# A change to a kernel

A Trainium2 kernel in raw Bass. Each change is traced through the code before it is run; then its result is given, and at the end why.

## The inputs

From the reference program:

~~~python
kernel_name = 'mk_perceiver_d2_seqx_r4_5b85a5'
~~~

The reference program's inputs, by name, type and shape:

~~~text
x: float32 [64, 64, 256]
ctx_1024: float32 [64, 256, 256]
mask_BxS2_ik0: int32 [64, 256]
L0_xattn_Wq: float32 [256, 256]
L0_xattn_bq: float32 [256]
L0_xattn_Wk: float32 [256, 256]
L0_xattn_bk: float32 [256]
L0_xattn_Wv: float32 [256, 256]
L0_xattn_bv: float32 [256]
L0_xattn_Wo: float32 [256, 256]
L0_xattn_bo: float32 [256]
L0_attn_context: float32 [2, 512, 192]
L0_attn_Wq: float32 [256, 1024]
L0_attn_Wk: float32 [192, 1024]
L0_attn_Wv: float32 [192, 1024]
L0_attn_Wout: float32 [1024, 256]
L0_attn_bout: float32 [256]
L0_ffn_ew: float32 [6, 3]
L0_ffn_act_w: float32 [6]
L0_ffn_We: float32 [20, 256, 256]
L0_ffn_be: float32 [20, 256]
L0_ffn_Wq: float32 [6, 256, 256]
L0_ffn_Wk: float32 [6, 256, 256]
L0_ffn_Wv: float32 [6, 256, 256]
L0_ffn_Wo: float32 [6, 256, 256]
L0_ffn_ln_g: float32 [256]
L0_ffn_ln_b: float32 [256]
L1_attn_A: float32 [16]
L1_attn_W_b: float32 [16, 256]
L1_attn_b_b: float32 [16]
L1_attn_W_c: float32 [256, 16]
L1_attn_b_c: float32 [256]
L1_attn_D: float32 [256]
L1_attn_W_t: float32 [1, 256]
L1_attn_b_t: float32 [1]
L1_attn_W_o: float32 [256, 256]
L1_attn_b_o: float32 [256]
L1_ffn_W_fc: float32 [1024, 256]
L1_ffn_b_fc: float32 [1024]
L1_ffn_A_fc: float32 [16, 256]
L1_ffn_B_fc: float32 [1024, 16]
L1_ffn_W_proj: float32 [256, 1024]
L1_ffn_b_proj: float32 [256]
L1_ffn_A_proj: float32 [16, 1024]
L1_ffn_B_proj: float32 [256, 16]
~~~

## The kernel

This version passes the check below. Parts that the changes do not touch are left out, as marked.

~~~python
from contextlib import ExitStack
import concourse.bass as bass
from concourse import mybir
F32 = mybir.dt.float32
I32 = mybir.dt.int32
ALU = mybir.AluOpType
ACT = mybir.ActivationFunctionType
AX = mybir.AxisListType
RMAX = bass.bass_isa.ReduceOp.max
P = 128
B, S, D = 64, 64, 256
TOK = B * S
# ... lines 13 to 16 left out
NBLK = TOK // BLK
# ... lines 18 to 117 left out
def pairs(eng, step, peel=True):
    step(0, 0, True, False)
    step(1, 1, False, False)
    with eng.Fori(1, NBLK // 2 - 1) as i:
        for j in range(2):
            step(i * 2 + j, j, False, False)
    step(NBLK - 2, 0, False, False)
    step(NBLK - 1, 1, False, True)
def block_rows(x):
    return x.rearrange("(s p) d -> p s d", p=P)
class FfnWeights:
# ... lines 129 to 231 left out
    def vector_quantise(self, dve, bank, m):
# ... lines 233 to 238 left out
        dve.reciprocal(self.inv_scale[:, one], self.scale[:, one]).then_inc(self.quant_step, 1)
# ... lines 240 to 301 left out
class WideFront:
# ... lines 303 to 386 left out
        of = (self.c_sb, self.w_v_all, self.w_k_all, self.w_q_all)[m]
# ... lines 388 to 399 left out
    def vector_scales(self, dve, bank):
# ... lines 401 to 403 left out
        dve.reciprocal(self.down[:, :], self.up[:, :]).then_inc(self.scale_step, 1)
# ... lines 405 to 423 left out
        for at, of in ((0, self.K_AT), (1, self.V_AT)):
# ... lines 425 to 427 left out
        for at, of in ((0, self.K_AT), (1, self.V_AT)):
# ... lines 429 to 474 left out
class ContextFront:
    NBUF = 8
    EVEN = {0: (0, 0, 0), 2: (0, 1, 0), 4: (0, 0, 4), 6: (0, 1, 4)}
    ODD = {1: (1, 0), 3: (0, 2), 5: (1, 2), 7: (1, 4)}
    def __init__(self, mem, x_in, ctx_even, ctx_odd):
# ... lines 480 to 486 left out
        self.x_loaded = [mem.sem(f"x_loaded{i}") for i in range(self.NBUF)]
        self.ctx_loaded = [mem.sem(f"ctx_loaded{i}") for i in range(self.NBUF)]
# ... lines 489 to 507 left out
def stage_masked_attention(nc, mem, const, front, common, x_in, ctx_in, mask_in, W_turned, b_columns, b_o):
    HEADS, DIM = 16, 16
    HALF_HEADS = P // DIM
    PAIRS = HEADS // 2
    KT = CTX // P
    UNITS = TOK // P
    STEPS = PAIRS
    PER_BATCH = STEPS // 2
    ROW, ROWS = 4, 2 * DIM
    GROUPS = 2 * DH
# ... lines 518 to 552 left out
    row_sum = mem.sb("row_sum", [P, 2, PAIRS])
    inv_sum = mem.sb("inv_sum", [P, 2, PAIRS])
# ... lines 555 to 587 left out
    exp_done = mem.sem("exp_done")
# ... lines 589 to 592 left out
    inv_ready = mem.sem("inv_ready")
# ... lines 594 to 597 left out
    y_ready = mem.sem("y_ready")
# ... lines 599 to 601 left out
    def units(eng, body):
        body(0, 0, True, False)
        body(1, 1, False, False)
        with eng.Fori(1, UNITS // 2 - 1) as i:
            for k in range(2):
                body(i * 2 + k, k, False, False)
        body(UNITS - 2, 0, False, False)
        body(UNITS - 1, 1, False, True)
# ... lines 610 to 615 left out
    def has_second(u):
        return not isinstance(u, int) or u + 2 < UNITS
# ... lines 618 to 620 left out
    def _(sp):
# ... lines 622 to 639 left out
        units(sp, load_unit)
    @block.gpsimd
    def _(pool):
# ... lines 643 to 666 left out
        def scale_probs(u, t):
            b, s = t // PER_BATCH, t % PER_BATCH
            pool.wait_ge(inv_ready, u * STEPS + t + 1)
            two = slice(s * 2, s * 2 + 2)
            pool.tensor_tensor(prob[:, b, two, :], prob[:, b, two, :], inv_sum[:, b, two].unsqueeze(2).to_broadcast([P, 2, CTX]), ALU.mult)\
# ... lines 672 to 706 left out
        units(pool, body)
    @block.tensor
    def _(pe):
# ... lines 710 to 737 left out
        def project_v(v_, b, behind_output):
            pe.wait_ge(k_copied, v_ * 2 + 2)
            if behind_output is not None:
                pe.wait_ge(y_ready, behind_output)
# ... lines 742 to 777 left out
        def attend(u, k, j):
            b, hf = j // DH, j % DH
            pe.wait_ge(turn_copied, u * STEPS + 2 * j + 2)
            if j == 0:
                pe.wait_ge(v_copied, u * 2 + 2)
            if hf == 0 and (b == 1 or positive(u)):
                pe.wait_ge(o_picked, u * 4 + b * 2)
            for kt in range(KT):
                for r in range(ROW):
                    p = hf * ROW + r
                    mm = pe.matmul(heads[r * ROWS:(r + 1) * ROWS, hf * P:(hf + 1) * P], v[:, k, b * KT + kt, p * ROWS:(p + 1) * ROWS],
                                   probT[:, b * PER_BATCH + p // 2, p % 2, kt, :], start=(kt == 0), stop=(kt == KT - 1))
            mm.then_inc(heads_ready, 1)
        def attend_batch(u, k, b):
            for j in range(b * DH, (b + 1) * DH):
                attend(u, k, j)
        def body(u, k, first, last):
# ... lines 795 to 801 left out
            if last:
                pe.wait_ge(v_copied, UNITS * 2)
# ... lines 804 to 844 left out
        units(pe, body)
        attend_batch(UNITS - 1, 1, 1)
        pe.wait_ge(y_ready, UNITS - 1)
        project_o(UNITS - 1, 1)
    @block.scalar
    def _(act):
# ... lines 851 to 876 left out
        def exp(u, t):
            b, s = t // PER_BATCH, t % PER_BATCH
            act.wait_ge(min_found, u * STEPS + t + 1)
            for i in range(2):
                p = s * 2 + i
                ins = act.activation(prob[:, b, p, :], prob[:, b, p, :], ACT.Exp, bias=row_min[:, b, p:p + 1], scale=-1.0,
                                     accum_out=row_sum[:, b, p:p + 1])
            ins.then_inc(exp_done, 1)
# ... lines 885 to 889 left out
        def body(u, k, first, last):
# ... lines 891 to 906 left out
            if last:
                act.wait_ge(ctx_split, UNITS)
# ... lines 909 to 936 left out
        units(act, body)
    @block.vector
    def _(dve):
# ... lines 940 to 997 left out
        def invert(u, t):
            b, s = t // PER_BATCH, t % PER_BATCH
            two = slice(s * 2, s * 2 + 2)
            dve.wait_ge(exp_done, u * STEPS + t + 1)
            dve.reciprocal(inv_sum[:, b, two], row_sum[:, b, two]).then_inc(inv_ready, 1)
        def finish(u, k):
            dve.wait_ge(bias_added, u + 1)
            dve.wait_ge(y_mm, u + 2)
            dve.tensor_tensor(x_of(u), ring[0][:, 0:D], x_of(u), ALU.add).then_inc(y_ready, 1)
        def body(u, k, first, last):
# ... lines 1008 to 1010 left out
            invert(u, 2)
# ... lines 1012 to 1017 left out
            invert(u, 3)
# ... lines 1019 to 1024 left out
            invert(u, 4)
# ... lines 1026 to 1029 left out
            invert(u, 5)
# ... lines 1031 to 1035 left out
            invert(u, 6)
            if not last:
                k_lo(u + 1, 1 - k, 1)
            invert(u, 7)
            if last:
                dve.wait_ge(y_ready, SUB)
                front.vector_stats(dve, 0)
            pick(u, k, 0)
            if not first:
                finish(u - 1, 1 - k)
# ... lines 1046 to 1050 left out
            if not last:
                find_min(u + 1, 1 - k, 1)
                invert(u + 1, 0)
                find_min(u + 1, 1 - k, 2)
                find_min(u + 1, 1 - k, 3)
                invert(u + 1, 1)
# ... lines 1057 to 1082 left out
        invert(0, 0)
        find_min(0, 0, 2)
        find_min(0, 0, 3)
        invert(0, 1)
        units(dve, body)
        pick(UNITS - 1, 1, 1)
        finish(UNITS - 1, 1)
def stage_wide_attention(nc, mem, const, front, cell_front, x_out):
    CD, KEYS, HEADS, DIM = front.CD, front.KEYS, front.HEADS, front.DIM
    KB, CP, CT = front.KB, front.CP, front.CT
    HALF = BLK // 2
    UNITS = HEADS * NBLK
# ... lines 1095 to 1126 left out
    row_sum = mem.sb("row_sum", [P, 2, SUB])
    inv_sum = mem.sb("inv_sum", [P, 2, SUB])
# ... lines 1129 to 1148 left out
    exp_done = mem.sem("exp_done")
    inv_ready = mem.sem("inv_ready")
# ... lines 1151 to 1156 left out
    y_ready = mem.sem("y_ready")
# ... lines 1158 to 1198 left out
    def _(sp):
# ... lines 1200 to 1207 left out
        def unit(pair, par, n, u_par, edge):
# ... lines 1209 to 1219 left out
            if h == HEADS - 1 and n >= 2:
                store(n - 2, y_stored)
        def store(n, stored):
            sp.wait_ge(y_added, n * 2 + ((HEADS - 1) * NBLK + 1) * 2)
            sp.dma_start(block_rows(x_out[n * BLK:(n + 1) * BLK, :]), x_all[:, n * SUB:(n + 1) * SUB, :]).then_inc(stored, 16)
# ... lines 1225 to 1228 left out
        for n in (NBLK - 2, NBLK - 1):
            store(n, cell_front.x_stored)
    @block.gpsimd
    def _(pool):
# ... lines 1233 to 1252 left out
        with pool.Fori(NBLK, UNITS) as u:
# ... lines 1254 to 1256 left out
    def _(pe):
# ... lines 1258 to 1283 left out
        def attend(u, u_par, hf, par, part):
            if part == 0:
                for s in range(2):
                    for a in (HI, LO):
                        pe.wait_ge(turned[a][hf * 2 + s], u * 16 + 16)
                if not isinstance(u, int) or u >= 1:
                    pe.wait_ge(o_lo, u * 2 - 1 + hf)
            for k in range(KB // 2):
                kb = part * (KB // 2) + k
                for i, (a, b) in enumerate(PASSES):
                    mm = pe.matmul(pv_banks[hf][:, :], v[:, par, a, kb, :], probT[:, u_par, hf, :, b, kb, :],
                                   start=(kb == 0 and i == 0), stop=(kb == KB - 1 and i == 2))
            if part == 1:
                mm.then_inc(pv_ready, 1)
        def project_out(half, hf, par):
# ... lines 1299 to 1303 left out
            mm.then_inc(y_ready, 1)
# ... lines 1305 to 1308 left out
        def unit(pair, par, n, u_par, edge):
# ... lines 1310 to 1314 left out
            for s in range(SUB):
# ... lines 1316 to 1321 left out
                if s < 2 or edge != "last":
                    pe.wait_ge(exp_done, g + s + 1)
# ... lines 1324 to 1337 left out
                if s == 3:
                    attend(u, u_par, 0, par, 0)
                elif edge != "first":
                    hf, part = (s + 1) // 2, (s + 1) % 2
                    attend(u - 1, 1 - u_par, hf, before, part)
# ... lines 1343 to 1374 left out
        for hf, part in ((0, 1), (1, 0), (1, 1)):
            attend(UNITS - 1, 1, hf, 1, part)
        for hf in range(2):
            half = UNITS * 2 - 2 + hf
# ... lines 1379 to 1381 left out
    def _(act):
# ... lines 1383 to 1401 left out
        def exp(u, u_par, s):
# ... lines 1403 to 1406 left out
            act.activation(prob[:, s % 2, :], score[:, s % 2, :], ACT.Exp, bias=neg_max[:, s % 2:s % 2 + 1], scale=s_up[:, 0:1],
                           accum_out=row_sum[:, u_par, s:s + 1]).then_inc(exp_done, 1)
        def take_leading(u, s):
            g = u * SUB + s
            act.wait_ge(exp_done, g + 1)
# ... lines 1412 to 1463 left out
        for hf in range(2):
            output_hi(UNITS * 2 - 2 + hf, hf)
    @block.vector
    def _(dve):
# ... lines 1468 to 1484 left out
        def add_output(half, hf, n, u_par):
            dve.wait_ge(y_ready, half + 1)
            for s in range(hf * 2, hf * 2 + 2):
                x = x_all[:, rows(n * SUB + s, 1), :].rearrange("p s d -> p (s d)")
                ins = dve.scalar_tensor_tensor(x, misc_ps[:, s % 2 * D:(s % 2 + 1) * D], inv_sum[:, u_par, s:s + 1], x, ALU.mult, ALU.add)
# ... lines 1490 to 1496 left out
        def invert_sum(u, u_par, s):
            dve.wait_ge(exp_done, u * SUB + s + 1)
            dve.reciprocal(inv_sum[:, u_par, s:s + 1], row_sum[:, u_par, s:s + 1]).then_inc(inv_ready, 1)
# ... lines 1500 to 1554 left out
        for hf in range(2):
            output_lo(UNITS * 2 - 2 + hf, hf)
            add_output(UNITS * 2 - 2 + hf, hf, NBLK - 1, 1)
def stage_cell(nc, mem, const, front, ahead, x_in, W_own, ln_g, ln_b, x_out):
    HEADS = 8
    DIM = D // HEADS
    ROW = HEADS // DH
    GROUPS = SUB * DH
# ... lines 1563 to 1596 left out
    row_sum = mem.sb("row_sum", [P, ROW, GROUPS])
    inv_sum = mem.sb("inv_sum", [P, ROW, GROUPS])
# ... lines 1599 to 1619 left out
    proj_ready = mem.sem("proj_ready")
# ... lines 1621 to 1628 left out
    exp_done = mem.sem("exp_done")
    summed = mem.sem("summed")
    inv_ready = mem.sem("inv_ready")
# ... lines 1632 to 1634 left out
    y_ready = mem.sem("y_ready")
    y_stored = ahead.x_stored
    block = mem.block()
    W_LOADS = 3
    PAIRS = 3 * NODES
    RAW_EDGE, RAW_W = 0, MAT
    last_node = kT
    STORED = 16 * NODES // 2
    raw_places, RAW = front.raw_places, front.RAW
    def raw(n, at):
        return raw_places[n % RAW][:, at:at + MAT].rearrange("p (h o) -> p h o", h=DH)
    def made_of(c):
        return w_stage[:, FUSED_AT:SET] if c % 2 == 0 else odd_fused
    def weight(part, at, ih, cols):
        return w_set[:, part, at + ih * D + cols.start:at + ih * D + cols.stop]
    def half(h):
        return slice(h * P, (h + 1) * P)
    def fused_at(f):
        return FUSED_AT + f * MAT
    def set_number(i, c):
        return i * NODES + c + 1
    EARLY = ROW // 2
    RING_SLOT, RING_LAST, RING_END, RING_AHEAD = 6, 8, 6, 2 * DH + EARLY
    LATE_AT, EARLY_AT, Q_AT = 0, ROW - EARLY, ROW
    PROJ_SLOT, PROJ_LAST, PROJ_AHEAD = 4, 6, 2 * 6
    RING_ROUND = (2 * NODES - 2) * RING_SLOT + 2 * RING_LAST
    PROJ_ROUND = (2 * NODES - 2) * PROJ_SLOT + 2 * PROJ_LAST
    assert RING_ROUND % 2 == 0 and RING_AHEAD % 2 == 0
    def ring_at(i, c, X):
        return i * RING_ROUND + RING_AHEAD + (2 * c + X) * RING_SLOT + (X * (RING_LAST - RING_SLOT) if c == NODES - 1 else 0)
    def ring_end_at(i, X):
        return i * RING_ROUND + RING_AHEAD + (2 * NODES - 2) * RING_SLOT + X * RING_END
    def output_at(X, final):
        return EARLY_AT if final and X == 1 else Q_AT
    def proj_at(i, c, X):
        return i * PROJ_ROUND + PROJ_AHEAD + (2 * c + X) * PROJ_SLOT + (X * (PROJ_LAST - PROJ_SLOT) if c == NODES - 1 else 0)
    def attention(i, c, X):
        return i * (2 * NODES) + 2 * c + X
    def node_at(i, c, X):
        return (i * (2 * NODES - 2) + 2 * c + X) * DH
    def rounds(eng, body):
        body(0, False)
        with eng.Fori(1, ITER - 1) as i:
            body(i, False)
        body(ITER - 1, True)
    def slots():
        for c in range(NODES):
            for X in range(2):
                yield c, X
    @block.sync
    def _(sp):
        def store_set(c):
            sp.wait_ge(staged, c + 1)
            sp.dma_start(set_dram[(c - 1) % NODES], made_of(c)).then_inc(stage_stored[c % 2], 16)
        sp.dma_start(x_ln[:, :, :], block_rows(x_in[0:BLK, :])).then_inc(x_loaded, 16)
        sp.dma_start(g_row[:, :], ln_g.partition_broadcast(P)).then_inc(rows_loaded, 16)
        sp.dma_start(b_row[:, :], ln_b.partition_broadcast(P)).then_inc(rows_loaded, 16)
        sp.wait_ge(front.x_stored, 32)
        for n in range(RAW, PAIRS):
            sp.wait_ge(fused_ready, n - RAW + 1)
            front.load_pair(sp, n)
            if (n - RAW) % 3 == 2:
                store_set((n - RAW) // 3)
        for c in range((PAIRS - RAW) // 3, NODES):
            store_set(c)
        sp.wait_ge(norm.xn_ready, 1)
        sp.dma_start(x_ln[:, :, :], block_rows(x_in[BLK:2 * BLK, :])).then_inc(x_loaded, 16)
        def body(i, last):
            for X in range(2):
                if not isinstance(i, int) or i >= 1:
                    sp.wait_ge(y_stored[X], i * 16)
                elif X == 0:
                    sp.wait_ge(stage_stored[1], STORED)
                sp.dma_start(x_res[:, X], block_rows(x_in[rows((i * 2 + X) * BLK, BLK), :])).then_inc(res_loaded[X], 16)
            if not last:
                for X in range(2):
                    sp.wait_ge(norm.xn_ready, (i + 1) * 2 + X)
                    sp.dma_start(x_ln[:, :, :], block_rows(x_in[rows(((i + 1) * 2 + X) * BLK, BLK), :])).then_inc(x_loaded, 16)
        rounds(sp, body)
        i = ITER - 1
        sp.wait_ge(proj_ready, proj_at(i, 3, 0) + PROJ_SLOT)
        for k in range(ahead.NBUF):
            ahead.load_rows(sp, k, k)
        for k in (0, 2, 3):
            ahead.load_context(sp, k // 2, k)
        sp.wait_ge(proj_ready, proj_at(i, 3, 1) + PROJ_SLOT)
        for k in (1, 5):
            ahead.load_context(sp, k // 2, k)
        sp.wait_ge(acc_ready, (attention(i, 4, 1) + 1) * DH)
        for k in (4, 6, 7):
            ahead.load_context(sp, k // 2, k)
    @block.gpsimd
    def _(pool):
        for X in range(2):
            norm.gpsimd_rstd(pool, X)
        def split_fused(number):
            pool.wait_ge(set_hi, number * 2 + 2)
            pool.tensor_tensor(w_set[:, LO, FUSED_AT:SET], w_stage[:, FUSED_AT:SET], w_set[:, HI, FUSED_AT:SET].bitcast(F32), ALU.subtract)\
                .then_inc(fused_lo, 1)
        def body(i, last):
            for c in range(NODES):
                if not (last and c == NODES - 1):
                    split_fused(set_number(i, c))
                if c in (3, 4) and not last:
                    norm.gpsimd_rstd(pool, (i + 1) * 2 + c - 3)
            for X in range(2):
                last_norm.gpsimd_rstd(pool, i * 2 + X)
        rounds(pool, body)
    @block.tensor
    def _(pe):
        pe.wait_ge(w_loaded, 16 * W_LOADS)
        for n in range(PAIRS):
            e = edge[n // 3][n % 3]
            pe.wait_ge(raw_loaded[n % RAW], 16 * (n // RAW + 1))
            for oh in range(DH):
                at = n * DH + oh
                for mh in range(DH):
                    mm = pe.matmul(bias_bank[:, at:at + 1], raw(n, RAW_W)[:, mh, oh * P:(oh + 1) * P], be[:, mh, e:e + 1],
                                   start=(mh == 0), stop=(mh == DH - 1))
            if n >= ROW:
                pe.wait_ge(fused_done, n - ROW + 1)
            for ih in range(DH):
                for mh in range(DH):
                    mm = pe.matmul(score[n % ROW][:, ih * D:(ih + 1) * D], raw(n, RAW_EDGE)[:, mh, ih * P:(ih + 1) * P],
                                   raw(n, RAW_W)[:, mh, :], start=(mh == 0), stop=(mh == DH - 1))
            mm.then_inc(fused_ready, 1)
        pe.wait_ge(fused_done, 3 * NODES)
        pe.wait_ge(biases_done, 1)
        def ring_bank(use, n):
            if not isinstance(use, int) or use >= 2:
                pe.wait_ge(ring_copied, use - 1)
            return ring[n % 2]
        def turn_input(blk, X, banks=score):
            pe.wait_ge(norm.xn_ready, blk + 1)
            for h in range(DH):
                for s in range(SUB):
                    mm = pe.transpose(banks[h][:, s * P:(s + 1) * P], xn[:, X, s, h * P:(h + 1) * P], ident[:, :])
                mm.then_inc(proj_ready, 1)
        def scores_free(a, banks=ROW):
            if not isinstance(a, int) or a >= 1:
                pe.wait_ge(subtracted, (a - 1) * ROW + banks)
        def project_rows(dst, f, oh, src):
            for j, (a, b) in enumerate(PASSES):
                for ih in range(DH):
                    mm = pe.matmul(dst[:, :], weight(a, fused_at(f), ih, half(oh)), src[:, b, ih, :],
                                   start=(j == 0 and ih == 0), stop=(j == 2 and ih == DH - 1))
            return mm
        def project_k(c, X, halves=range(DH)):
            k_src = node[:, X, :, place(source[c][1])]
            for oh in halves:
                project_rows(score[oh], 1, oh, k_src).then_inc(proj_ready, 1)
        def project_q(use, n, c, X):
            q_src = node[:, X, :, place(source[c][0])]
            for oh in range(DH):
                project_rows(ring_bank(use + oh, n + oh), 0, oh, q_src).then_inc(ring_ready, 1)
        def project_v(c, X):
            v_src = node[:, X, :, place(source[c][2])]
            for pair in range(SUB // 2):
                for s in range(2):
                    for j, (a, b) in enumerate(PASSES):
                        for ih in range(DH):
                            mm = pe.matmul(score[2 + pair][:, s * D:(s + 1) * D], v_src[:, a, ih, half(2 * pair + s)],
                                           weight(b, fused_at(2), ih, slice(0, D)),
                                           start=(j == 0 and ih == 0), stop=(j == 2 and ih == DH - 1))
                mm.then_inc(proj_ready, 1)
        def scores(use, proj):
            pe.wait_ge(proj_copied, proj)
            for hf in range(DH):
                pe.wait_ge(ring_copied, use + hf + 1)
# ... lines 1804 to 1839 left out
        def attend(X):
            for s in range(SUB):
                for b in range(2):
                    tok = slice(s * P + b * S, s * P + (b + 1) * S)
                    for hf in range(DH):
                        keys = slice(hf * S, (hf + 1) * S)
                        for r in range(ROW):
                            mm = pe.matmul(ring[hf][r * DIM:(r + 1) * DIM, tok], v[keys, X, s, b, r * DIM:(r + 1) * DIM],
                                           probT[keys, r, tok], start=True, stop=True)
                        if s == SUB - 1 and b == 1:
                            mm.then_inc(attended, 1)
# ... lines 1851 to 1883 left out
        def body(i, last):
            for c, X in slots():
# ... lines 1886 to 1892 left out
                attend(X)
# ... lines 1894 to 1899 left out
                elif c < NODES - 1:
# ... lines 1901 to 1915 left out
                    scores(use + Q_AT, proj_at(i, c, X) + PROJ_SLOT)
                else:
# ... lines 1918 to 1926 left out
                    pe.wait_ge(proj_copied, proj_at(i, c, X) + DH)
# ... lines 1928 to 1930 left out
                    scores(use + Q_AT + DH, proj_at(i, c, X) + PROJ_LAST)
        rounds(pe, body)
    @block.scalar
    def _(act):
# ... lines 1935 to 1950 left out
        def copy_input(proj, X, banks=score):
            for h in range(DH):
                act.wait_ge(proj_ready, proj + h + 1)
                act.activation(node[:, X, HI, place(-1), h, :], banks[h][:, :], ACT.Copy).then_inc(input_hi, 1)
        def copy_k(proj, c, halves=range(DH)):
            for oh in halves:
                act.wait_ge(proj_ready, proj + oh + 1)
# ... lines 1958 to 1962 left out
        def copy_v(proj, X):
            for pair in range(SUB // 2):
                src = score[2 + pair][:, :].rearrange("p (s d) -> p s d", s=2)
                act.wait_ge(proj_ready, proj + pair + 1)
# ... lines 1967 to 1971 left out
        def exp(a, r, X):
            act.wait_ge(subtracted, a * ROW + r + 1)
            act.activation(prob[:, X, r, :], prob[:, X, r, :], ACT.Exp, scale=SCALE).then_inc(exp_done, 1)
# ... lines 1975 to 1996 left out
        def store(i, X):
            act.wait_ge(y_ready, i * 2 + X + 1)
            act.dma_start(block_rows(x_out[rows((i * 2 + X) * BLK, BLK), :]), x_res[:, X]).then_inc(y_stored[X], 16)
        def body(i, last):
            for c, X in slots():
# ... lines 2002 to 2014 left out
                if final and X == 1:
                    store(i, 0)
# ... lines 2017 to 2020 left out
                if c < NODES - 1:
                    copy_k(proj_at(i, c, X), c + 1, range(1) if behind else range(DH))
                elif not last:
                    copy_input(proj_at(i, c, X), X)
# ... lines 2025 to 2034 left out
                if behind:
                    copy_k(proj_at(i, c, X), c + 1, range(1, DH))
                if c == NODES - 1:
                    for pair in range(SUB // 2):
                        if pair == 0 and not (isinstance(i, int) and i == 0 and X == 0):
                            act.wait_ge(y_ready, i * 2 + X)
# ... lines 2041 to 2049 left out
                if c < NODES - 1:
                    copy_v(proj_at(i, c, X) + DH, X)
                    copy_q(use + Q_AT, Q_AT, c + 1)
                else:
                    if not last:
                        copy_v(proj_at(i, c, X) + DH, X)
                    if not last:
                        copy_k(proj_at(i, c, X) + 2 * DH, 0)
                        copy_q(use + Q_AT + DH, Q_AT + DH, 0)
                    if not (final and X == 0):
                        store(i, X)
# ... lines 2061 to 2064 left out
    def _(dve):
        def normalise(blk, X, turned):
            dve.wait_ge(x_loaded, (blk + 1) * 16)
            norm.vector_stats(dve, blk, x_ln)
            if turned is not None:
                dve.wait_ge(proj_ready, turned)
# ... lines 2071 to 2117 left out
        def add_up(a, X, r):
            dve.wait_ge(exp_done, a * ROW + r + 1)
            dve.tensor_reduce(row_sum[:, r, :], groups(prob[:, X, r, :]), AX.X, ALU.add).then_inc(summed, 1)
        def invert_and_divide(a, X, part):
            some = slice(0, EARLY) if part == 0 else slice(EARLY, ROW)
            dve.wait_ge(summed, a * ROW + some.stop)
            dve.reciprocal(inv_sum[:, some, :], row_sum[:, some, :]).then_inc(inv_ready, 1)
            dve.wait_ge(inv_ready, a * 2 + part + 1)
            for r in range(some.start, some.stop):
                dve.tensor_tensor(groups(prob[:, X, r, :]), groups(prob[:, X, r, :]),
                                  inv_sum[:, r, :].unsqueeze(2).to_broadcast([P, GROUPS, S]), ALU.mult).then_inc(prob_ready, 1)
# ... lines 2129 to 2131 left out
        def finish(i, X, last):
            blk = i * 2 + X
            use = ring_end_at(i, X) if last else ring_at(i, NODES - 1, X)
            dve.wait_ge(ring_copied, use + output_at(X, last) + DH)
            last_norm.vector_stats(dve, blk, z)
            last_norm.vector_apply(dve, blk, z, False, z)
            dve.wait_ge(last_norm.xn_ready, blk + 1)
            dve.tensor_tensor(z[:, :, :], z[:, :, :], g_row[:, :].unsqueeze(1).to_broadcast([P, SUB, D]), ALU.mult).then_inc(z_step, 1)
            dve.wait_ge(res_ready, blk + 1)
            dve.wait_ge(z_step, blk + 1)
            dve.tensor_tensor(x_res[:, X], x_res[:, X], z[:, :, :], ALU.add).then_inc(y_ready, 1)
# ... lines 2143 to 2151 left out
        def body(i, last):
            for c, X in slots():
# ... lines 2154 to 2163 left out
                if final and X == 1:
                    finish(i, 0, last)
# ... lines 2166 to 2185 left out
                if c in (3, 4) and X == 0 and not last:
                    Y = c - 3
                    turned = Y * 6 + DH if isinstance(i, int) and i == 0 else proj_at(i, NODES - 1, Y) - PROJ_ROUND + DH
                    normalise((i + 1) * 2 + Y, Y, turned)
                if c == NODES - 1 and not (final and X == 0):
                    finish(i, X, last)
        rounds(dve, body)
def stage_context_attention(nc, mem, const, front, x_out):
    PAIR = 2 * S
    UNITS = TOK // PAIR
    NBUF = front.NBUF
# ... lines 2197 to 2201 left out
    mean_var = mem.sb("mean_var", [P, NBUF, 2])
    var_eps = mem.sb("var_eps", [P, 2, 1])
    rstd = mem.sb("rstd", [P, NBUF, 1])
# ... lines 2205 to 2210 left out
    row_sum = mem.sb("row_sum", [P, 2])
    inv_sum = mem.sb("inv_sum", [P, 2])
# ... lines 2213 to 2230 left out
    exp_done = mem.sem("exp_done")
# ... lines 2232 to 2234 left out
    inv_ready = mem.sem("inv_ready")
    y_ready = mem.sem("y_ready")
    y_stored = [mem.sem(f"y_stored{i}") for i in range(2)]
    block = mem.block()
    def units(eng, step, tail):
        for k in range(NBUF):
            step(k, k)
        with eng.Fori(1, UNITS // NBUF - 1) as i:
            for k in range(NBUF):
                step(i * NBUF + k, k)
        for k in range(NBUF):
            step(UNITS - NBUF + k, k)
        tail()
# ... lines 2248 to 2252 left out
        return front.piece(k, 1).rearrange("p (h c) -> p h c", h=DH)
    def loaded(u, k):
        return 16 * ((u - k) // NBUF + 1) if isinstance(u, int) else (u - k) * (16 // NBUF) + 16
    def turns_to(u, k, part):
        return u * 2 + part + 1 if even(k) else u * 2 + 2
    def copies_to(u, k):
        return (u - k) * 3 + k // 2 * 6 + (4 if even(k) else 6)
    def exists(u, k, ahead):
        return not isinstance(u, int) or 0 <= u + ahead < UNITS
    @block.sync
    def _(sp):
        def load(u, k, n):
            sp.wait_ge(y_ready, u - NBUF + 1)
            front.load_rows(sp, u, k)
            front.load_context(sp, n, k)
        for X in range(2):
            sp.wait_ge(front.x_stored[X], 16 * (NBLK // 2))
        with sp.Fori(1, UNITS // NBUF) as i:
            for k in range(NBUF):
                load(i * NBUF + k, k, i * (NBUF // 2) + k // 2)
    @block.gpsimd
    def _(pool):
        def store(u, k):
            pool.wait_ge(var_ready, u + 1)
            pool.tensor_tensor(var_eps[:, k % 2, :], mean_var[:, k, 1:2], const["eps"][:, 0:1], ALU.add).then_inc(eps_added, 1)
            pool.wait_ge(eps_added, u + 1)
            pool.tensor_tensor(rstd[:, k, :], var_eps[:, k % 2, :], mhalf[:, 0:1], ALU.pow).then_inc(rstd_ready, 1)
        units(pool, store, lambda: None)
    @block.tensor
    def _(pe):
        def turn_unit(u, k):
            j = k % 2
            pe.wait_ge(xn_ready, u + 1)
            for part in range(3 if even(k) else 1):
                bank = turn[part if even(k) else 3]
                if part == 0:
                    for h in range(DH):
                        mm = pe.transpose(bank[:, h * P:(h + 1) * P], xn[:, j, h * P:(h + 1) * P], ident[:, :])
                else:
                    if part == 1:
                        pe.wait_ge(ctx_loaded[k], loaded(u, k))
                    for t in range(2 * KT):
                        mm = pe.transpose(bank[:, t * P:(t + 1) * P],
                                          ctx_of(k)[:, t // KT, t % KT, (part - 1) * P:part * P], ident[:, :])
                mm.then_inc(turned, 1)
        def scores(u, k):
            j = k % 2
            pe.wait_ge(turn_copied, copies_to(u, k))
            if even(k):
                pe.wait_ge(rest_copied, u + 2)
            else:
                pe.wait_ge(ctx_loaded[k], loaded(u, k))
            if exists(u, k, -2):
                pe.wait_ge(exp_done, u - 1)
            for b in range(2):
                for h in range(DH):
                    mm = pe.matmul(score[j][b * S:(b + 1) * S, 0:CTX], xnT[:, j, h, b * S:(b + 1) * S],
                                   ctxT_of(k)[:, h, b * CTX:(b + 1) * CTX], start=(h == 0), stop=(h == DH - 1))
            mm.then_inc(score_ready, 1)
        def turn_probs(u, k):
            j = k % 2
            pe.wait_ge(exp_done, u + 1)
            if exists(u, k, -1):
                pe.wait_ge(probT_copied, u)
            for t in range(KT):
                mm = pe.transpose(probT_ps[:, t * P:(t + 1) * P], prob[:, j, t * P:(t + 1) * P], ident[:, :])
            mm.then_inc(probT_ready, 1)
        def attend(u, k):
            j = k % 2
            pe.wait_ge(probT_copied, u + 1)
            if exists(u, k, -1):
                pe.wait_ge(y_ready, u)
            for b in range(2):
                for t in range(KT):
                    mm = pe.matmul(out_ps[b * S:(b + 1) * S, 0:D], probT[:, j, t, b * S:(b + 1) * S],
                                   ctx_of(k)[:, b, t, :], start=(t == 0), stop=(t == KT - 1))
            mm.then_inc(out_ready, 1)
        def step(u, k):
            scores(u, k)
            if exists(u, k, -1):
                turn_probs(u - 1, (k - 1) % NBUF)
            if exists(u, k, 1):
                turn_unit(u + 1, (k + 1) % NBUF)
            if exists(u, k, -1):
                attend(u - 1, (k - 1) % NBUF)
        def tail():
            turn_probs(UNITS - 1, NBUF - 1)
            attend(UNITS - 1, NBUF - 1)
        turn_unit(0, 0)
        keep_clock(pe, ident, out_ps, 24)
        units(pe, step, tail)
    @block.scalar
    def _(act):
        def copy_turned(u, k):
            j = k % 2
            for part in range(2 if even(k) else 1):
                bank = turn[part if even(k) else 3]
                act.wait_ge(turned, turns_to(u, k, part))
                if part == 0:
                    if exists(u, k, -2):
                        act.wait_ge(score_ready, u - 1)
                    act.activation(xnT[:, j].rearrange("p h t -> p (h t)"), bank[:, 0:D], ACT.Copy).then_inc(turn_copied, 2)
                else:
                    act.activation(ctxT_of(k)[:, part - 1, :], bank[:, :], ACT.Copy).then_inc(turn_copied, 2)
        def copy_probT(u, k):
            act.wait_ge(probT_ready, u + 1)
            if exists(u, k, -2):
                act.wait_ge(out_ready, u - 1)
            act.activation(probT[:, k % 2].rearrange("p t q -> p (t q)"), probT_ps[:, 0:KT * P], ACT.Copy).then_inc(probT_copied, 1)
        def exp(u, k):
            j = k % 2
            act.wait_ge(max_ready, u + 1)
            if exists(u, k, -2):
                act.wait_ge(probT_ready, u - 1)
                act.wait_ge(inv_ready, u - 1)
            act.activation(prob[:, j, :], score[j][:, 0:CTX], ACT.Exp, bias=neg_max[:, j:j + 1],
                           accum_out=row_sum[:, j:j + 1]).then_inc(exp_done, 1)
        def step(u, k):
            if exists(u, k, -1):
                copy_probT(u - 1, (k - 1) % NBUF)
            exp(u, k)
            if exists(u, k, 1):
                copy_turned(u + 1, (k + 1) % NBUF)
            if exists(u, k, -1):
                store(u - 1, (k - 1) % NBUF)
        def store(u, k):
            act.wait_ge(y_ready, u + 1)
            act.dma_start(x_out[rows(u * PAIR, PAIR), :], y_sb[:, k % 2, :]).then_inc(y_stored[k % 2], 16)
        def tail():
            copy_probT(UNITS - 1, NBUF - 1)
            store(UNITS - 1, NBUF - 1)
        copy_turned(0, 0)
        units(act, step, tail)
        for j in range(2):
            act.wait_ge(y_stored[j], 16 * (UNITS // 2))
    @block.vector
    def _(dve):
        def ln_stats(u, k):
            dve.wait_ge(x_loaded[k], loaded(u, k))
            dve.bn_stats(stats[:, k % 2, :], x_sb[:, k, :]).then_inc(stats_ready, 1)
            dve.wait_ge(stats_ready, u + 1)
            dve.memset(cell[:, :], 0.0)
            dve.bn_aggr(mean_var[:, k, :], stats[:, k % 2, :]).then_inc(var_ready, 1)
        def copy_turned(u, k):
            if even(k):
                dve.wait_ge(turned, turns_to(u, k, 2))
                dve.tensor_copy(ctxT_of(k)[:, 1, :], turn[2][:, :]).then_inc(rest_copied, 2)
        def ln_apply(u, k):
            dve.wait_ge(rstd_ready, u + 1)
            if exists(u, k, -2):
                dve.wait_ge(turned, turns_to(u - 2, k - 2, 0))
            dve.wait_ge(var_ready, u + 1)
            dve.tensor_scalar(xn[:, k % 2, :], x_sb[:, k, :], mean_var[:, k, 0:1], rstd[:, k, :],
                              ALU.subtract, ALU.mult).then_inc(xn_ready, 1)
        def find_max(u, k):
            j = k % 2
            dve.wait_ge(score_ready, u + 1)
            dve.tensor_reduce(row_max[:, j:j + 1], score[j][:, 0:CTX], AX.X, ALU.max).then_inc(max_found, 1)
            dve.wait_ge(max_found, u + 1)
            if exists(u, k, -2):
                dve.wait_ge(exp_done, u - 1)
            dve.tensor_scalar(neg_max[:, j:j + 1], row_max[:, j:j + 1], -1.0, None, ALU.mult).then_inc(max_ready, 1)
        def finish(u, k):
            j = k % 2
            dve.wait_ge(exp_done, u + 1)
            dve.reciprocal(inv_sum[:, j:j + 1], row_sum[:, j:j + 1]).then_inc(inv_ready, 1)
            dve.wait_ge(inv_ready, u + 1)
            dve.wait_ge(out_ready, u + 1)
            if exists(u, k, -2):
                dve.wait_ge(y_stored[j], 16 * ((u - j) // 2) if isinstance(u, int) else (u - j) * 8)
            dve.scalar_tensor_tensor(y_sb[:, j, :], out_ps[:, 0:D], inv_sum[:, j:j + 1], x_sb[:, k, :],
                                     ALU.mult, ALU.add).then_inc(y_ready, 1)
        def step(u, k):
            find_max(u, k)
            if exists(u, k, 2):
                ln_stats(u + 2, (k + 2) % NBUF)
            if exists(u, k, 1):
                copy_turned(u + 1, (k + 1) % NBUF)
            if exists(u, k, -1):
                finish(u - 1, (k - 1) % NBUF)
            if exists(u, k, 2):
                ln_apply(u + 2, (k + 2) % NBUF)
        for k in range(2):
            ln_stats(k, k)
            ln_apply(k, k)
        copy_turned(0, 0)
        units(dve, step, lambda: finish(UNITS - 1, NBUF - 1))
def stage_scan(nc, mem, const, ffn, x_in, A, W_b, b_b, W_c, b_c, D_skip, W_t, b_t, W_o, b_o):
    N = A.shape[0]
    DELTA_SCALE, DELTA_MIN = 0.99, 0.01
    DELTA_AT = 32
    EARLY = 4
    HI, LO = 0, 1
    PASSES = ((HI, HI), (HI, LO), (LO, HI))
    F32R = mybir.dt.float32r
    TURNED = 3
    ident = const["ident"]
    bank = [mem.ps(f"bank{i}", [P, 512]) for i in range(8)]
    turn_banks, in_banks, out_banks, prep_banks = bank[0:2], bank[2:3], bank[4:6], bank[6:8]
    ffn_banks = [bank[3], bank[6], bank[7]]
    norm = BlockNorm(mem, const, turn_banks)
    wo = mem.sb("wo", [P, DH, D])
    woT = mem.sb("woT", [P, DH, D])
    woT_skip = mem.sb("woT_skip", [P, DH, D])
    wc = mem.sb("wc", [P, DH, N + 1])
    wb = mem.sb("wb", [N, D])
    wt = mem.sb("wt", [N, D])
    w_in = mem.sb("w_in", [P, DH, DELTA_AT + N])
    rows2 = mem.sb("rows2", [DH, P])
    skip = mem.sb("skip", [P, DH])
    a_col = mem.sb("a_col", [N, 1])
    bb_col = mem.sb("bb_col", [N, 1])
    bt_col = mem.sb("bt_col", [N, 1])
    half_bt = mem.sb("half_bt", [N, 1])
    bo_row = mem.sb("bo_row", [N + 1, D])
    w_state = mem.sb("w_state", [N + 1, D])
    x_all = ffn.x_all
    skip_split = mem.sb("skip_split", [P, 2, DH, D], F32R)
    in_split = mem.sb("in_split", [P, 2, DH, DELTA_AT + N], F32R)
    xnT = mem.sb("xnT", [P, TURNED, 2, DH, BLK], F32R)
    gate = mem.sb("gate", [N, BLK])
    decay = mem.sb("decay", [N, BLK])
    drive = mem.sb("drive", [N, BLK])
    state = mem.sb("state", [N + 1, 2, BLK])
    w_loaded = mem.sem("w_loaded")
    zeroed = mem.sem("zeroed")
    prep_ready = mem.sem("prep_ready")
    prep_copied = mem.sem("prep_copied")
    prep_done = mem.sem("prep_done")
    prep_step = mem.sem("prep_step")
    turn_hi = mem.sem("turn_hi")
    x_loaded = [mem.sem(f"x_loaded{n}") for n in range(EARLY)]
    rest_loaded = mem.sem("rest_loaded")
    in_ready = mem.sem("in_ready")
    tanh_done = mem.sem("tanh_done")
    drive_done = mem.sem("drive_done")
    gate_step = mem.sem("gate_step")
    decay_done = mem.sem("decay_done")
    starts_cut = mem.sem("starts_cut")
    state_done = mem.sem("state_done")
    out_ready = mem.sem("out_ready")
    y_ready = mem.sem("y_ready")
    block = mem.block()
    LOADS = 12
    def of_block(n):
        return x_all[:, rows(n * SUB, SUB), :]
    def steps(eng, step):
        for n in range(NBLK):
            step(n, n % 2, n == 0)
    def follows(n, ahead):
        return not isinstance(n, int) or n + ahead < NBLK
    @block.sync
    def _(sp):
        sp.dma_start(of_block(0), block_rows(x_in[0:BLK, :])).then_inc(x_loaded[0], 16)
        sp.wait_ge(zeroed, 2)
        col = lambda v: v.rearrange("(n a) -> n a", a=1)
        sp.dma_start(wo[:, :, :], W_o.rearrange("(t p) i -> p t i", p=P)).then_inc(w_loaded, 16)
        sp.dma_start(wb[:, :], W_b).then_inc(w_loaded, 16)
        sp.dma_start(wt[:, :], W_t.rearrange("a d -> (a d)").partition_broadcast(N)).then_inc(w_loaded, 16)
        for t in range(DH):
            sp.dma_start(wc[:, t, 0:N], W_c[t * P:(t + 1) * P, :]).then_inc(w_loaded, 16)
            sp.dma_start(wc[:, t, N:N + 1], col(b_c[t * P:(t + 1) * P])).then_inc(w_loaded, 16)
        sp.dma_start(rows2[:, :], D_skip.rearrange("(t p) -> t p", p=P)).then_inc(w_loaded, 16)
        sp.dma_start(a_col[:, :], col(A)).then_inc(w_loaded, 16)
        sp.dma_start(bb_col[:, :], col(b_b)).then_inc(w_loaded, 16)
        sp.dma_start(bt_col[:, :], b_t.partition_broadcast(N)).then_inc(w_loaded, 16)
        sp.dma_start(bo_row[N:N + 1, :], b_o.rearrange("(a d) -> a d", a=1)).then_inc(w_loaded, 16)
        for n in range(1, EARLY):
            sp.dma_start(of_block(n), block_rows(x_in[n * BLK:(n + 1) * BLK, :])).then_inc(x_loaded[n], 16)
        sp.dma_start(x_all[:, EARLY * SUB:, :], block_rows(x_in[EARLY * BLK:, :])).then_inc(rest_loaded, 16)
# ... lines 2523 to 2532 left out
    def _(pe):
# ... lines 2534 to 2556 left out
        def project_out(n, j, first):
# ... lines 2558 to 2560 left out
            for half in range(2):
                if not first:
                    pe.wait_ge(y_ready, n * 2 + half - 1)
# ... lines 2564 to 2571 left out
        def step(n, j, first):
# ... lines 2573 to 2592 left out
        steps(pe, step)
        ffn.tensor_low_rank(pe, ffn_banks, ffn.fc_loras, ffn.loras)
    @block.scalar
    def _(act):
# ... lines 2597 to 2616 left out
        def step(n, j, first):
# ... lines 2618 to 2636 left out
        steps(act, step)
    @block.vector
    def _(dve):
# ... lines 2640 to 2682 left out
        def finish(n):
            for half in range(2):
                x = x_all[:, rows(n * SUB + half * 2, 2), :].rearrange("p s d -> p (s d)")
                dve.wait_ge(out_ready, n * 2 + half + 1)
                dve.tensor_tensor(x, out_banks[half][:, :], x, ALU.add).then_inc(y_ready, 1)
        def step(n, j, first):
# ... lines 2689 to 2706 left out
            finish(n)
# ... lines 2708 to 2724 left out
        steps(dve, step)
def stage_ffn(nc, mem, const, ffn, x_out):
# ... lines 2727 to 2743 left out
    y_ready = mem.sem("y_ready")
# ... lines 2745 to 2759 left out
    def _(pe):
# ... lines 2761 to 2775 left out
        def project(n, j, first, last):
            for s in range(SUB):
                if s % 2 == 0 and not first:
                    pe.wait_ge(y_ready, n * 2 + s // 2 - 1)
# ... lines 2780 to 2787 left out
        def step(n, j, first, last):
# ... lines 2789 to 2792 left out
        pairs(pe, step)
    @block.scalar
    def _(act):
# ... lines 2796 to 2808 left out
        def store(n, j, first, last):
            act.wait_ge(y_ready, (n + 1) * 2)
            act.dma_start(block_rows(x_out[rows(n * BLK, BLK), :]), of_block(n)).then_inc(y_stored, 16)
        def step(n, j, first, last):
# ... lines 2813 to 2815 left out
            store(n, j, first, last)
        turned_hi(0)
        pairs(act, step)
        act.wait_ge(y_stored, 16 * NBLK)
    @block.vector
    def _(dve):
# ... lines 2822 to 2824 left out
        def finish(n):
            dve.wait_ge(bias_added, n + 1)
            for half in range(2):
                x = x_all[:, rows(n * SUB + half * 2, 2), :].rearrange("p s d -> p (s d)")
                dve.wait_ge(out_ready, n * 2 + half + 1)
                dve.tensor_tensor(x, out_banks[half][:, :], x, ALU.add).then_inc(y_ready, 1)
# ... lines 2831 to 2842 left out
        def step(n, j, first, last):
# ... lines 2844 to 2848 left out
            finish(n)
# ... lines 2850 to 2852 left out
        pairs(dve, step)
def build(nc, a, out):
# ... lines 2855 to 2859 left out
    with ExitStack() as outer:
# ... lines 2861 to 2885 left out
        with ExitStack() as both:
            shared = Memory(nc, both, "tail")
# ... lines 2888 to 2928 left out
~~~

## The check

Each version is built for the chip and then run in the instruction-level simulator with its race detector on. The run must end, and the outputs must be finite and agree with the reference within bounds. A version can fail by a data race, a semaphore race, a deadlock, NaN or inf, wrong values, a read of memory that it has not written, or a refusal by the build. The simulator fills memory that was never written with NaN and refuses most reads of bytes that still belong to an earlier tile.

## Change 1, to the kernel above

~~~diff
--- before.py
+++ after.py
@@ -1717,7 +1717,6 @@
             ahead.load_rows(sp, k, k)
         for k in (0, 2, 3):
             ahead.load_context(sp, k // 2, k)
-        sp.wait_ge(proj_ready, proj_at(i, 3, 1) + PROJ_SLOT)
         for k in (1, 5):
             ahead.load_context(sp, k // 2, k)
         sp.wait_ge(acc_ready, (attention(i, 4, 1) + 1) * DH)
~~~

### Trace

1. The diff has one hunk, in the sync engine's tail of `stage_cell`. It removes `sp.wait_ge(proj_ready, proj_at(i, 3, 1) + PROJ_SLOT)`, which stood before `for k in (1, 5): ahead.load_context(sp, k // 2, k)`. The places touched are the context pieces 1 and 5 of `ContextFront`, their `ctx_loaded` semaphores, and the wait on `proj_ready`. No increment, shape or buffer is changed.

2. Numbers. TOK = 64 * 64 = 4096. A block holds SUB * P rows; `range(SUB)` with `(0..3)` uses and [P, 512] banks give SUB = 4 and BLK = 512, so NBLK = 8 and ITER = 4. Uses of node 3 as an inner slot and `attention(i, 4, 1)` as the last one suggest NODES = 5, although the defining line is left out. PROJ_ROUND = 8 * 4 + 2 * 6 = 44 and PROJ_AHEAD = 12. With i = 3: proj_at(3, 3, 0) = 132 + 12 + 24 = 168, so the first wait asks for 172. proj_at(3, 3, 1) = 172, so the removed wait asked for 176.

3. What do the four increments between 172 and 176 stand for? `project_k` increments `proj_ready` once per `oh`, two in all, and `project_v` once per pair, two in all. They come from slot c = 3, X = 1. Their matmuls read `node[:, X, :, place(source[c][1])]` and `v_src = node[:, X, :, place(source[c][2])]` with X = 1. `project_q` reads the same X half of `node` too. At 172 only the X = 0 slot's K and V projections are finished; the X = 1 ones, and `attend(X)` of that slot before them, may be wholly in the future.

4. Which memory do pieces 1 and 5 occupy? The printed table reads `ODD = {1: (1, 0), 3: (0, 2), 5: (1, 2), 7: (1, 4)}`, and even pieces have first index 0: `EVEN = {0: (0, 0, 0), 2: (0, 1, 0), ...}`. The expressions that turn this into addresses, and the build's choice of `ctx_even` and `ctx_odd`, are left out. The loads show the correspondence: pieces 0, 2 and 3 go after slot (3, 0), pieces 1 and 5 had to go after slot (3, 1), and pieces 4, 6 and 7 go after `acc_ready` for (4, 1). Pieces 1 and 5 are the odd ones with leading index 1, and piece 3 with leading index 0 goes early. That matches places indexed by X inside storage the cell still uses, most plausibly the per-X node places.

5. Does another wait on the sync queue close the gap? Before the loop stands only the 172 wait and the issue of pieces 0, 2, 3 and the rows. Issue of a DMA on this sync queue waits for no earlier DMA; the Trainium skill's DMA page says that DMA engines do not wait on semaphores, so only the issuing sequencer's waits hold them. The next wait, on `acc_ready`, comes after pieces 1 and 5.

6. Could the waits inside `load_context` hold them back? Its body is left out. In `stage_context_attention`, `load` puts `sp.wait_ge(y_ready, u - NBUF + 1)` itself before `front.load_rows` and `front.load_context`, so the printed callers supply their own ordering. No printed line gives `load_context` knowledge of `proj_ready`.

7. Could program order on the PE help? After slot (3, 0)'s fourth projection increment, PE goes on to `scores`, then slot (3, 1): `attend(X)` and its projections. Those are later on the PE and nothing ties them before the DMA. A write of the X = 1 storage therefore stands unordered against the matmuls that count 173 to 176. In the other direction, the sync engine signals nothing that PE waits for in this stage.

8. Do counts or semaphores otherwise break? `ctx_loaded[k]` has one semaphore per piece, each incremented as before, and `loaded(u, k)` for the first use stays 16. Here the removed wait cannot make a deadlock. The order in which one queue issues 0, 2, 3, 1, 5 is unchanged, and pieces 4, 6, 7 keep their guard.

9. Would it surface as wrong values first? If the DMA lands early, the last round's node inputs for X = 1 are replaced by context data, which would alter the output. The race detector looks at unordered accesses, and those are there on every schedule.

10. Weighing. The one fault is the unordered DMA write of pieces 1 and 5 against PE reads for slot (3, 1) in the last round. What stays unseen is the exact aliasing of `ctx_odd`, though the staged waits and the table indices point to live storage. The forecast is a data race reported between a context load and the tensor engine's reads.

Verdict before the run: it fails with a data race (chance of passing: 8 in 100).

### Result

The version failed with a data race.

~~~text
RaceCondition: Single-core race (core 0)
READ(ahead_node) without proper synchronization with prior op WRITE(ahead_home) that updates ahead_ctx_loaded1 to 16, but this READ only waited on ahead_ctx_loaded1 >= 0 since its last clear or decrement (1 increments before that are not counted). The prior op is SDMA packets on HWDGE queue of SP (qSPDynamicHW) engines 0,1,2,3,4,5,6,7,8,9,10,11,12,13,14,15 (#712 on engine 0).
Prior Instruction I-15311 :  SP DMACopy out=[dt.float32@ahead_home_set+12288:[[24576, 128], [6144, 2], [1, 1024]]] in=[dt.float32@in_ctx_odd_set:[[1024, 256], [1, 1], [1, 1024]]] queue=qSPDynamicHW mode=Copy oob_is_err=True cce_op=AluOpType.bypass single_packet=False ant_dge_precooked=False  update:S[ahead_ctx_loaded1]+=16
Current Instruction I-23869 :  PE Matmult wait:S[cell_subtracted]>=178 out=[dt.float32@cell_score0_set:[[512, 128], [1, 512]]] in=[dt.float32r@ahead_node_set+12288:[[24576, 128], [1, 512]], dt.float32r@cell_w_set_set+1536:[[5120, 128], [1, 128]]] start_tensor_calc=True stop_tensor_calc=False tile_size=(128, 128) tile_position=(0, 0) 
~~~

## Trying a fix

Steps 3, 4 and 7 found this fault: I-15311 is piece 1's load, writing `ahead_home_set+12288`; I-23869, waiting for `cell_subtracted` 178, is likely `project_k` in slot (3, 1), reading `ahead_node_set+12288`. Pieces 1 and 5 need a later wait; the remaining `acc_ready` one can serve both.

~~~diff
--- before.py
+++ after.py
@@ -1718,8 +1718,6 @@
         for k in (0, 2, 3):
             ahead.load_context(sp, k // 2, k)
-        for k in (1, 5):
-            ahead.load_context(sp, k // 2, k)
         sp.wait_ge(acc_ready, (attention(i, 4, 1) + 1) * DH)
-        for k in (4, 6, 7):
+        for k in (1, 4, 5, 6, 7):
             ahead.load_context(sp, k // 2, k)
     @block.gpsimd
~~~

`acc_ready` for attention (4, 1) is likely raised by the PE, whose program places it after slot (3, 1)'s projections, so both odd loads follow those reads. The removed `proj_ready` wait stays out. Each piece keeps one increment on its own semaphore, and nothing printed in this stage waits for them, so no deadlock is expected. The risk rests on the left-out `acc_ready` increments; pieces 4, 6 and 7 already rely on that wait. Chance of passing: 95 in 100.

The patched version passed the check.

The run confirms that the remaining `acc_ready` wait orders the two odd loads well enough for the check; it did not run on a chip. The patch cures the fault but adds more order than needed: both loads could go once slot (3, 1)'s projections are done, so overlap between there and `acc_ready` for (4, 1) is given up. The tries guessed at the left-out `acc_ready` increments. The message shows the conflict for piece 1 alone; piece 5 was not tested alone.

## Why change 1 failed

A load into reused storage must follow the last read of those bytes; the rule comes from the code and the message. Before the change, SP held pieces 1 and 5 until `proj_ready` counted slot (3, 1)'s two K and two V increments. On a chip the fault can do harm too: by the Trainium skill's DMA page only the issuing sequencer's waits hold a DMA back, so context data can replace a projection's input. No chip run shows it.

The trace in hindsight. The forecast was right. Steps 3 to 5 decided it. Step 2 is false in "suggest NODES = 5": five nodes would give at most 4 * 10 * 4 = 160 subtractions, fewer than the message's wait needs; six fits, with `attention(3, 3, 1)` = 43 and 44 * 4 + 2 = 178. So "PROJ_ROUND = 8 * 4 + 2 * 6 = 44" is 10 * 4 + 12 = 52, "168" is 192, "172" is 196 and "176" is 200 (steps 2, 3, 5 and 7 carry them on). Step 5's "Before the loop stands only the 172 wait" omits the earlier waits on the queue, such as `y_stored[X]` at 48, none of which covers slot (3, 1). Step 4 is false in "Pieces 1 and 5 are the odd ones with leading index 1": the table also gives `7: (1, 4)`, and piece 7 is loaded later, behind `acc_ready`. Step 7 is false in "the sync engine signals nothing that PE waits for in this stage": PE waits for `raw_loaded`, whose later loads the sync engine issues through `front.load_pair(sp, n)`; those come before the rounds and order nothing here. Step 10 names the wrong tensor in "the exact aliasing of `ctx_odd`": in the message `in_ctx_odd_set` is the source of the load, and the storage written is `ahead_home`. Steps 4 and 6 rested on left-out addresses and on `load_context`'s body; the message settles the aliasing for piece 1. For piece 5 neither the message nor the patched version's pass shows it, since that version holds both pieces back.

To carry over. When a wait before a prefetch into reused storage is removed, find which slot's reads its count covered and check whether any remaining wait on the issuing queue, passed before the DMA is issued, is ordered after those reads, whether by that count, by a later point of the same engine or through another engine that waited for them.
